# A change to a kernel

A Trainium2 kernel in raw Bass. Each change is traced through the code before it is run; then its result is given, and at the end why.

## The inputs

From the reference program:

~~~python
kernel_name = 'mk_decoder_preln_d1_seqx_r4_9d57a5'
~~~

The reference program's inputs, by name, type and shape:

~~~text
x: float32 [8, 256, 1024]
ctx_4096: float32 [8, 256, 1024]
L0_attn_Win: float32 [128, 1024]
L0_attn_bin: float32 [128]
L0_attn_ln1_w: float32 [4, 128]
L0_attn_ln1_b: float32 [4, 128]
L0_attn_phz_re: float32 [4, 128]
L0_attn_phz_im: float32 [4, 128]
L0_attn_lc_re: float32 [4, 128]
L0_attn_lc_im: float32 [4, 128]
L0_attn_sc_lin: float32 [4, 128]
L0_attn_ln2_w: float32 [4, 128]
L0_attn_ln2_b: float32 [4, 128]
L0_attn_W1: float32 [4, 512, 128]
L0_attn_b1: float32 [4, 512]
L0_attn_W2: float32 [4, 128, 512]
L0_attn_b2: float32 [4, 128]
L0_attn_lnl_w: float32 [128]
L0_attn_lnl_b: float32 [128]
L0_attn_Wout: float32 [1024, 128]
L0_attn_bout: float32 [1024]
L0_xattn_conv_w: float32 [1, 2, 7]
L0_xattn_bn_gamma: float32 [1]
L0_xattn_bn_beta: float32 [1]
L0_ffn_gate_w: float32 [1024, 8]
L0_ffn_expert_w: float32 [8, 1024, 1024]
~~~

## The kernel

This version passes the check below. Parts that the changes do not touch are left out, as marked.

~~~python
from contextlib import ExitStack
import concourse.bass as bass
from concourse import mybir
F32 = mybir.dt.float32
I32 = mybir.dt.int32
U32 = mybir.dt.uint32
BF16 = mybir.dt.bfloat16
ALU = mybir.AluOpType
ACT = mybir.ActivationFunctionType
AX = mybir.AxisListType
ds = bass.ds
P = 128
# ... lines 13 to 19 left out
def decoder_kernel(nc, x, ctx_map, w_in, b_in, ln1_w, ln1_b, phz_re, phz_im, lc_re, lc_im, sc_lin, ln2_w, ln2_b,
                   w1, b1, w2, b2, lnl_w, lnl_b, w_out, b_out, conv_w, bn_gamma, bn_beta, gate_w, expert_w, out):
    B, S, D = x.shape
    DM = w_in.shape[0]
    NL = ln1_w.shape[0]
    FF = w1.shape[1]
    E = gate_w.shape[1]
    N = B * S
    NT = N // P
    KD = D // P
    FT = FF // P
    CW = BANK
    CH = N // CW
# ... lines 33 to 51 left out
    with ctx:
# ... lines 53 to 65 left out
        bank = [ctx.enter_context(nc.psum_tensor(f"bank{i}", [P, BANK], F32)) for i in range(8)]
        ident = sb("ident", [P, P])
        ones = sb("ones", [P, P])
# ... lines 69 to 94 left out
        w1raw = in_t(FF).rearrange("p (t m) -> p t m", t=FT)
# ... lines 96 to 175 left out
        def products(pe, t):
            for n in range(2):
# ... lines 178 to 181 left out
                nc.tensor.matmul(to, yn[:, t * P:(t + 1) * P], wout_t[:, cols], start=True, stop=False)
                nc.tensor.matmul(to, b_rows, b_part[:, cols], start=False, stop=False)
                pe.wait_ge(x_in[t % RQ], IN_EMBED + (t // RQ) * 16 + 16)
                nc.tensor.matmul(to, ident[:, :], X[:, t, cols], start=False, stop=True).then_inc(o2_mm, 1)
        def rows(act, t):
            for n in range(2):
                hold(act, o2_mm, 2 * t + n + 1)
                nc.scalar.copy(X[:, t, n * BANK:(n + 1) * BANK], bank[2 + 2 * (t % 2) + n][:, :]).then_inc(x1_done, 1)
        VISITS = NL * CH
        FINAL = VISITS + CH
        QUICK = 2
        WINDOW = 8 * QUICK
        LOW, HIGH = -0.5, 0.0
        AIM = KS - WINDOW / 2 + 0.5
        AIM_S = 2 * AIM - S
# ... lines 197 to 207 stand in the diff
            n = 1
            for d in shape:
                n *= d
            so += n
            assert so <= 8192
            names = "abcd"[:len(shape)]
            return Tf[:, so - n:so].rearrange(f"p ({' '.join(names)}) -> p {' '.join(names)}", **dict(zip(names, shape)))
        cT = [Xf[:, 8192 + b * KD * S:8192 + (b + 1) * KD * S].rearrange("p (k s) -> p k s", k=KD) for b in range(KEPT - 1)] + [in_sel(KD, S)]
        tabf = tab.rearrange("p k l s -> p (k l s)")
        finf = fin[:, :, :].rearrange("p a n -> p (a n)")
        ROOMS = [[Xf[:, 2 * D:3 * D], Xf[:, 3 * D:4 * D]], [tabf[:, 0:D], tabf[:, D:2 * D]], [win_t.rearrange("p k m -> p (k m)"), finf]]
        def cin(b, h):
            return ROOMS[0 if b < 2 else 1 + b % 2][h]
        RING = KD
        Mw = M[:, :, :].rearrange("p k n -> p (k n)").bitcast(F32)
# ... lines 223 to 226 left out
        e_stat, e_mean, e_ve, e_rt, e_bc, e_bcs, e_h = (sem(n) for n in ("e_stat", "e_mean", "e_ve", "e_rt", "e_bc", "e_bcs", "e_h"))
# ... lines 228 to 232 left out
        w = in_sel(2, HT, S)
        w1s = [in_sel(FF) for _ in range(2)]
        w2c = [in_sel(FT, P) for _ in range(2)]
        cs = [in_sel(P) for _ in range(2)]
        b1f = [in_sel(FT) for _ in range(2)]
# ... lines 238 to 252 left out
        hid = Xf[:, 0:2 * FT * CW].rearrange("p (q t n) -> p q t n", q=2, t=FT)
# ... lines 254 to 256 left out
        BC1, BC2, ZB, OB, HD, SMALL, TURN = 0, 1, 2, 3, (4, 5), 6, 7
# ... lines 258 to 261 left out
        sq2, var2, ve2, rt2, bc2, yn2 = (sem(n) for n in ("sq2", "var2", "ve2", "rt2", "bc2", "yn2"))
        act1, a_turn, b_turn, scanned, a_back, b_back, z_mm, h_mid = (sem(n) for n in ("act1", "a_turn", "b_turn", "scanned", "a_back", "b_back", "z_mm", "h_mid"))
        hid_mm, hid_act, o_mm, h_out = (sem(n) for n in ("hid_mm", "hid_act", "o_mm", "h_out"))
        def chunk(buf, v):
            return buf[:, (v % CH) * CW:(v % CH + 1) * CW]
        def by_seq(buf, v):
            return chunk(buf, v).rearrange("p (b s) -> p b s", b=BPC)
        def par(v, k):
            return layer_par[:, v // CH, k:k + 1]
# ... lines 271 to 278 left out
        def batch_at(s, after):
            b, h = divmod(s - FIRST - after, 2)
            return (b, h) if 0 <= b < B else (None, h)
        def starts(s, after):
            b, h = batch_at(s, after)
            return b if h == 0 else None
        def prepared(s):
            p, step = divmod(s + 3, CH)
            return [(0, 0), (0, 1), (0, 2)] if s == -2 else [(p, step)] if 0 < p < NL and step < 3 else []
        with nc.Block() as block:
            @block.sync
            def _(sp):
# ... lines 291 to 323 left out
                sp.dma_start(bout_b, b_out.rearrange("(a d) -> a d", a=1).to_broadcast([P, D])).then_inc(ld_bout, 16)
# ... lines 325 to 331 left out
                sp.dma_start(convw[:, :], conv_w.rearrange("a c j -> a (c j)").to_broadcast([P, 2 * TAPS])).then_inc(ld_misc, 16)
                sp.dma_start(bn_gb[:, 0:1], bn_gamma.rearrange("(a d) -> a d", a=1).to_broadcast([P, 1])).then_inc(ld_misc, 16)
                sp.dma_start(bn_gb[:, 1:2], bn_beta.rearrange("(a d) -> a d", a=1).to_broadcast([P, 1])).then_inc(ld_misc, 16)
# ... lines 335 to 345 left out
                sp.wait_ge(o_mm, VISITS)
# ... lines 347 to 349 left out
            def _(pool):
# ... lines 351 to 358 left out
                def doubled(m):
                    cb = c_m.unsqueeze(2).to_broadcast([P, NL, m])
                    sb_ = s_m.unsqueeze(2).to_broadcast([P, NL, m])
# ... lines 362 to 382 left out
                def power(v, ve_done, done):
                    pool.wait_ge(ve_done, v + 1)
                    g.tensor_tensor(rs[:, v % CH, :], ve[:, v % CH, :], neg_half[:, 0:TPC], ALU.pow).then_inc(done, 1)
                def turn_in(v):
                    hold(pool, act1, v + 1)
                    g.tensor_tensor(by_seq(b_buf, v), by_seq(yn, v), sin_t[:, v // CH:v // CH + 1, :].to_broadcast([P, BPC, S]), ALU.mult).then_inc(b_turn, 1)
                def turn_out(v):
                    hold(pool, scanned, v + 1)
                    g.tensor_tensor(by_seq(b_buf, v), by_seq(b_buf, v), sin_t[:, v // CH:v // CH + 1, :].to_broadcast([P, BPC, S]), ALU.mult).then_inc(b_back, 1)
                def first_thresholds(b):
                    e = b % 2
                    pool.wait_ge(c_mean, b * KD + KD)
                    chain(dev[e], mv_c[:, :, 1], pos_half[:, 0:KD], ALU.pow)
                    chain(t_lo[e], dev[e], c_low, ALU.mult)
                    chain(t_lo[e], t_lo[e], mv_c[:, :, 0], ALU.subtract)
                    chain(width[e], dev[e], c_width, ALU.mult)
                    chain(t_hi[e], t_lo[e], width[e], ALU.add)
                    chained(t0_set)
                def third_threshold(b):
                    e = b % 2
                    pool.wait_ge(s0_sum, b * (2 * KD) + 2 * KD)
                    chain(rise[e], s_hi[e], s_lo[e], ALU.subtract)
                    chain(inv[e], rise[e], rise[e], ALU.mult)
                    chain(inv[e], inv[e], c_one, ALU.add)
                    chain(inv[e], inv[e], c_inv, ALU.pow)
                    chain(inv[e], inv[e], rise[e], ALU.mult)
                    chain(miss[e], c_aim, s_lo[e], ALU.subtract)
                    chain(miss[e], miss[e], width[e], ALU.mult)
                    chain(miss[e], miss[e], inv[e], ALU.mult)
                    chain(t_1[e], t_lo[e], miss[e], ALU.add)
                    chained(t1_set)
                def other_end(b):
                    e = b % 2
                    pool.wait_ge(s1_sum, b * KD + KD)
                    hold(pool, sel_pool, n_chain[0])
                    g.tensor_scalar(side[e], s_1[e], AIM_S, None, ALU.is_le).then_inc(sel_pool, 1)
                    n_chain[0] += 1
                    chain(rise[e], rise[e], side[e], ALU.mult)
                    chain(rise[e], rise[e], s_lo[e], ALU.add)
                    chain(rise[e], rise[e], s_1[e], ALU.subtract)
                    chain(width[e], width[e], side[e], ALU.mult)
                    chain(width[e], width[e], t_lo[e], ALU.add)
                    chain(width[e], width[e], t_1[e], ALU.subtract)
                def last_threshold(b):
                    e = b % 2
                    chain(inv[e], rise[e], rise[e], ALU.mult)
                    chain(inv[e], inv[e], c_one, ALU.add)
                    chain(inv[e], inv[e], c_inv, ALU.pow)
                    chain(rise[e], rise[e], inv[e], ALU.mult)
                    chain(rise[e], rise[e], width[e], ALU.mult)
                    chain(miss[e], c_aim, s_1[e], ALU.subtract)
                    chain(miss[e], miss[e], rise[e], ALU.mult)
                    chain(t_2[e], t_1[e], miss[e], ALU.add)
                    chained(t2_set)
                g.memset(ident[:, :], 0.0).then_inc(const_ready, 1)
                g.memset(ones[:, :], 1.0).then_inc(const_ready, 1)
# ... lines 439 to 444 left out
                g.affine_select(out=ident[:, :], in_=ident[:, :], compare_op=ALU.not_equal, fill=1.0, base=0,
# ... lines 446 to 456 left out
                g.iota(io_part, [[0, 1]], base=0, channel_multiplier=1).then_inc(const_ready, 1)
                g.memset(cos_t[:, :, 0:1], 1.0)
                g.memset(sin_t[:, :, 0:1], 0.0).then_inc(tab_pool, 1)
                pool.wait_ge(set_dve, 17)
                g.tensor_tensor(tmp[:, 8, :], tmp[:, 6, :], pos_half[:, 0:NL], ALU.pow).then_inc(set_pool, 1)
                g.tensor_tensor(tmp[:, 9, :], tmp[:, 6, :], neg_half[:, 0:NL], ALU.pow).then_inc(set_pool, 1)
                for dst, val in ((c_low, LOW), (c_width, HIGH - LOW), (c_one, 1.0), (c_aim, AIM_S), (c_inv, -1.0)):
                    ins = g.memset(dst, val)
                ins.then_inc(sel_pool, 1)
                pool.wait_ge(set_dve, 20)
                for s in range(FIRST, SLOTS_END):
                    if 0 <= s + 4 < CH:
                        power_x(s + 4)
                    if s < -1:
                        for m in range(*((0, 4), (4, 7), (7, 8))[s + 4]):
# ... lines 472 to 494 stand in the diff
                def turn_free():
                    for done, n in in_turn[0]:
                        pe.wait_ge(done, n)
                def variance(v, first, done):
                    for i in range(TPC):
                        mm = nc.tensor.matmul(var_at(v, first)[:, i:i + 1], chunk(sq, v)[:, i * P:(i + 1) * P], inv_col[:, :], start=True, stop=True)
                    mm.then_inc(done, 1)
                def spread(v, to, done):
                    for i in range(TPC):
                        mm = nc.tensor.matmul(bank[to][:, i * P:(i + 1) * P], rs[:, v % CH, i:i + 1].to_broadcast([P, P]), ident[:, :], start=True, stop=True)
                    mm.then_inc(done, 1)
                def var_first(v):
                    pe.wait_ge(sq1, v + 1)
                    if v >= 1:
                        pe.wait_ge(ve1, v)
                    if 3 <= v < VISITS + 3:
                        pe.wait_ge(ve2, v - 2)
                    if v >= 1:
                        pe.wait_ge(b1_set, min(max(v - 2, 0) // CH, NL - 1) + 1)
# ... lines 514 to 518 left out
                    else:
                        pe.wait_ge(wo_set, 4)
                    spread(v, BC1, bc1)
                def var_second(v):
                    pe.wait_ge(sq2, v + 1)
                    pe.wait_ge(ve1, v + 3)
                    variance(v, False, var2)
                def spread_second(v):
                    pe.wait_ge(rt2, v + 1)
                    if v >= 1:
                        pe.wait_ge(yn2, v)
                    spread(v, BC2, bc2)
                def z(v):
                    pe.wait_ge(cs_set, v // CH + 1)
                    pe.wait_ge(a_back, v + 1)
# ... lines 534 to 539 stand in the diff
                    pe.wait_ge(w1_s, v // CH + 1)
                    pe.wait_ge(yn2, v + 1)
                    for t in range(FT):
                        if v * FT + t >= 2:
                            pe.wait_ge(hid_act, v * FT + t - 1)
                        nc.tensor.matmul(bank[HD[t % 2]][:, :], w1s[v // CH % 2][:, t * P:(t + 1) * P], chunk(yn, v), start=True, stop=True).then_inc(hid_mm, 1)
                def back(v, first, last):
                    if first == 0:
                        pe.wait_ge(w2_set, v // CH + 1)
                        if v >= 1:
                            pe.wait_ge(h_out, v)
                        pe.wait_ge(h_mid, v + 1)
                        nc.tensor.matmul(bank[OB][:, :], ident[:, :], chunk(H, v), start=True, stop=False)
                    for t in range(first, last):
                        pe.wait_ge(hid_act, v * FT + t + 1)
                        mm = nc.tensor.matmul(bank[OB][:, :], w2c[v // CH % 2][:, t, :], hid[:, v % 2, t, :], start=False, stop=(t == FT - 1))
                    if last == FT:
                        mm.then_inc(o_mm, 1)
                def fill(b, n):
# ... lines 559 to 562 left out
                    for k in (2 * n, 2 * n + 1):
                        for h in range(CT):
                            mm = nc.tensor.transpose(bank[TURN][:, (k % 2) * S + h * P:(k % 2) * S + (h + 1) * P],
                                                     cin(b, h)[:, k * P:(k + 1) * P], ident[:, :])
                    mm.then_inc(ctx_tp, 1)
                    in_turn[0] = [(ctx_set, 4 * b + n + 1)]
                def prepare(p, step):
                    if step == 0:
                        pe.wait_ge(w1_in, p * 16 + 16)
                        turn_free()
                        for t in range(FT):
                            mm = nc.tensor.transpose(bank[TURN][:, t * P:(t + 1) * P], w1raw[:, t, :], ident[:, :])
                        mm.then_inc(w1_tp, 1)
                        in_turn[0] = [(w1_u, p + 1), (w1_s, p + 1)]
                    if step == 1:
                        pe.wait_ge(w2_in, p * 16 + 16)
                        turn_free()
                        for t in range(FT):
                            mm = nc.tensor.matmul(bank[TURN][:, t * P:(t + 1) * P], w2raw[:, t * P:(t + 1) * P], center[:, :], start=True, stop=True)
                        mm.then_inc(w2_tp, 1)
                        in_turn[0] = [(w2_set, p + 1)]
                    if step == 2:
                        pe.wait_ge(w1_u, p + 1)
                        pe.wait_ge(ve1 if p == 0 else ve2, max(CH * p, 1))
# ... lines 587 to 598 stand in the diff
                        if t >= 1:
                            pe.wait_ge(emb_tpev, 2 * t + h - 1)
                        for j in range(4):
                            k = 4 * h + j
                            mm = nc.tensor.transpose(bank[HD[h]][:, j * P:(j + 1) * P], x_row(t)[:, k * P:(k + 1) * P], ident[:, :])
                        mm.then_inc(emb_tp, 1)
                def embedded(t):
                    q, u = divmod(t, TPC)
                    if u == 0 and q > 0:
                        pe.wait_ge(e_h, q)
                    pe.wait_ge(emb_tpev, 2 * t + 2)
                    for k in range(KD):
                        mm = nc.tensor.matmul(bank[OB][:, u * P:(u + 1) * P], win_t[:, k, :], x_t[t % 2][:, k, :], start=(k == 0), stop=(k == KD - 1))
                    mm.then_inc(emb_mm, 1)
                def embed(q):
# ... lines 614 to 619 left out
                    if q > 0:
                        pe.wait_ge(e_bcs, q)
# ... lines 622 to 624 left out
                nc.tensor.transpose(bank[0][:, 0:59], rows_raw[0:59, :], ident[0:59, 0:59]).then_inc(set_pe, 1)
# ... lines 626 to 633 left out
                pe.wait_ge(set_act, 2)
                for s in range(FIRST, SLOTS_END):
                    b0, h0 = batch_at(s, 0)
                    if 0 <= s + 4 < CH:
                        embed(s + 4)
                    if s == -4:
                        pe.wait_ge(ld_wout, 16)
                        pe.wait_ge(set_dve, 30)
                        for t in range(KD):
                            mm = nc.tensor.transpose(bank[t // 4][:, (t % 4) * P:(t % 4 + 1) * P], wo_raw[:, t * P:(t + 1) * P], ident[:, :])
                        mm.then_inc(wo_tp, 1)
                    if s == -3:
                        pe.wait_ge(wo_set, 2)
                        for n in range(2):
                            mm = nc.tensor.matmul(bank[n][:, :], block_par[:, 2:3].to_broadcast([P, P]), wo_t[:, n * BANK:(n + 1) * BANK], start=True, stop=True)
# ... lines 649 to 656 stand in the diff
                        back(s - 1, 0, 2)
                    if 0 <= s < VISITS:
                        var_second(s)
                    if 0 <= s - 1 < VISITS:
# ... lines 661 to 679 stand in the diff
                pe.wait_ge(b_split, 12)
                for t in range(EARLY):
                    products(pe, t)
                pe.wait_ge(off_set, 4)
                turn_free()
                nc.tensor.matmul(bank[TURN][:, 0:1], ones[:, :], off_any[:, 0:1], start=True, stop=True).then_inc(off_mm, 1)
            @block.scalar
            def _(act):
                a = nc.scalar
                def square(v, done):
                    a.activation(chunk(sq, v), chunk(H, v), ACT.Square).then_inc(done, 1)
                def last(v):
                    act.wait_ge(o_mm, v + 1)
                    a.activation(chunk(sq, v), bank[OB][:, :], ACT.Square, bias=par(v, B2)).then_inc(sq1, 1)
                    a.activation(chunk(H, v), bank[OB][:, :], ACT.Identity, bias=par(v, B2)).then_inc(h_out, 1)
# ... lines 695 to 697 left out
                def hidden(v):
                    act.wait_ge(b1_set, v // CH + 1)
                    for t in range(FT):
                        if v >= 2:
                            act.wait_ge(o_mm, v - 1)
                        act.wait_ge(hid_mm, v * FT + t + 1)
                        a.activation(hid[:, v % 2, t, :], bank[HD[t % 2]][:, :], ACT.Silu, bias=b1f[v // CH % 2][:, t:t + 1]).then_inc(hid_act, 1)
# ... lines 705 to 710 left out
                def count(b, at, sums, done, first, last):
                    for i in range(first, last):
                        out_ = unread[:, i, :] if b == 0 and done is not s2_sum else signs(b, i)
                        a.activation(out_, tile_y(b, i), ACT.Sign, bias=at[b % 2][:, i:i + 1], accum_out=sums[b % 2][:, i:i + 1]).then_inc(done, 1)
                def count_low(b, first, last):
                    hold(act, t0_set, b + 1)
                    count(b, t_lo, s_lo, s0_sum, first, last)
                def count_high(b, first, last):
                    hold(act, s0_sum, b * (2 * KD) + KD + first)
                    count(b, t_hi, s_hi, s0_sum, first, last)
                def count_third(b, first, last):
                    hold(act, t1_set, b + 1)
                    hold(act, s0_sum, b * (2 * KD) + 2 * KD)
                    count(b, t_1, s_1, s1_sum, first, last)
                def count_last(b, first, last):
                    hold(act, t2_set, b + 1)
                    hold(act, s1_sum, b * KD + KD)
                    if b >= 2:
                        hold(act, picked, 4 * (b - 1))
                    count(b, t_2, s_2, s2_sum, first, last)
                def prepare(p, step):
# ... lines 732 to 736 left out
                    if step == 1:
                        if p >= 2:
                            hold(act, o_mm, (p - 1) * CH)
                        act.wait_ge(w2_tp, p + 1)
                        a.copy(w2c[p % 2].rearrange("p t m -> p (t m)"), bank[TURN][:, :]).then_inc(w2_set, 1)
                def x_copies(q):
                    for t in range(q * TPC, (q + 1) * TPC):
                        for h in range(2):
# ... lines 745 to 747 left out
                            a.copy(x_t[t % 2][:, 4 * h:4 * h + 4, :], bank[HD[h]][:, :].rearrange("p (k n) -> p k n", k=4)).then_inc(emb_tpev, 1)
                    act.wait_ge(e_bc, q + 1)
                    a.copy(chunk(sq, q), bank[ZB][:, :]).then_inc(e_bcs, 1)
# ... lines 751 to 754 left out
                a.activation(layer_par[:, :, RHO], tmp[:, 10, :], ACT.Tanh).then_inc(set_act, 1)
                for s in range(FIRST, SLOTS_END):
                    b0, h0 = batch_at(s, 0)
                    if 0 <= s + 4 < CH:
                        x_copies(s + 4)
                    if s == -4:
                        act.wait_ge(wo_tp, 1)
                        for n in range(2):
                            a.copy(wo_t[:, n * BANK:(n + 1) * BANK], bank[n][:, :]).then_inc(wo_ev, 1)
                    if s < 0:
                        if 0 <= s + 2:
                            silu(s + 2)
                        copies(b0, 2 * h0)
                        act.wait_ge(emb_ev, s + 5)
                        square(s + 4, sq1)
# ... lines 770 to 811 stand in the diff
                        last(s - 1)
                    if b0 is not None:
                        copies(b0, 2 * h0 + 1)
                for t in range(EARLY):
                    rows(act, t)
            @block.vector
            def _(dve):
                v_ = nc.vector
                def turn_in(v):
                    hold(dve, act1, v + 1)
                    v_.tensor_tensor(by_seq(a_buf, v), by_seq(yn, v), cos_t[:, v // CH:v // CH + 1, :].to_broadcast([P, BPC, S]), ALU.mult).then_inc(a_turn, 1)
                def scan(v):
                    if v == 0:
                        dve.wait_ge(set_act, 3)
                    dve.wait_ge(a_turn, v + 1)
                    dve.wait_ge(b_turn, v + 1)
                    rho = par(v, RHO).to_broadcast([P, S])
# ... lines 829 to 833 left out
                def turn_out(v):
                    hold(dve, scanned, v + 1)
                    v_.tensor_tensor(by_seq(a_buf, v), by_seq(a_buf, v), cos_t[:, v // CH:v // CH + 1, :].to_broadcast([P, BPC, S]), ALU.mult).then_inc(a_back, 1)
                def middle(v):
                    dve.wait_ge(z_mm, v + 1)
                    v_.tensor_tensor(chunk(H, v), chunk(H, v), bank[ZB][:, :], ALU.add).then_inc(h_mid, 1)
                def plus_eps(v, first, var_done, done):
                    dve.wait_ge(var_done, v + 1)
                    v_.tensor_scalar(ve[:, v % CH, :], var_at(v, first), EPS, None, ALU.add).then_inc(done, 1)
                def scale(v, src, bc_done, done):
                    if v >= CH:
                        hold(dve, h_out, v - CH + 1)
                    dve.wait_ge(bc_done, v + 1)
                    v_.tensor_tensor(chunk(yn, v), chunk(H, v), bank[src][:, :], ALU.mult).then_inc(done, 1)
                def stats(b, h):
# ... lines 849 to 851 left out
                    for i in range(h * HT, (h + 1) * HT):
# ... lines 853 to 859 left out
                def without_under(b, h):
                    hold(dve, s2_sum, b * KD + (h + 1) * HT)
                    if b > 0:
                        hold(dve, round_max, (2 * b + h - 1) * 2 * HT)
                    ks = slice(h * HT, (h + 1) * HT)
                    v_.scalar_tensor_tensor(w[:, h, :, :], signs(b, ks), -FLT_MAX, tile_y(b, ks), ALU.mult, ALU.min).then_inc(w_set, 1)
                def greatest(b, h, r):
                    if r == 0:
                        hold(dve, w_set, 2 * b + h + 1)
                        if b >= 2:
                            hold(dve, picked, (b - 1) * 4)
                    else:
                        hold(dve, round_rep, (2 * b + h + 1) * HT)
                    for i in range(HT):
                        v_.max(top16[b % 2][:, h * HT + i, r * 8:(r + 1) * 8], w[:, h, i, :]).then_inc(round_max, 1)
                def taken(b, h):
                    hold(dve, round_max, (2 * b + h) * 2 * HT + HT)
                    for i in range(HT):
                        v_.match_replace(w[:, h, i, :], top16[b % 2][:, h * HT + i, 0:8], w[:, h, i, :], -FLT_MAX).then_inc(round_rep, 1)
                def pick(b):
                    e = b % 2
                    n = 4 * b
                    if b >= 1:
                        hold(dve, masked_out, (b - 1) * KD)
                    v_.tensor_scalar(rank[e], s_2[e], -0.5, float(KS - S // 2), ALU.mult, ALU.add).then_inc(picked, 1)
                    hold(dve, picked, n + 1)
                    v_.tensor_tensor(chosen, iota_lane[:, 0:WINDOW].unsqueeze(1).to_broadcast([P, KD, WINDOW]),
                                     rank[e].unsqueeze(2).to_broadcast([P, KD, WINDOW]), ALU.is_equal).then_inc(picked, 1)
                    hold(dve, picked, n + 2)
                    hold(dve, round_max, (2 * b + 2) * 2 * HT)
                    v_.tensor_tensor(chosen, chosen, top16[e], ALU.mult).then_inc(picked, 1)
                    hold(dve, picked, n + 3)
                    v_.tensor_reduce(thr[e], chosen, AX.X, ALU.add).then_inc(picked, 1)
                def mask(b, h):
                    hold(dve, picked, 4 * b + 4)
                    hold(dve, w_set, 2 * b + 2)
                    for i in range(h * HT, (h + 1) * HT):
                        v_.tensor_scalar(signs(b, i), tile_y(b, i), thr[b % 2][:, i:i + 1], 0.0, ALU.is_le, ALU.add,
                                         accum_out=m_cnt[:, b * KD + i:b * KD + i + 1]).then_inc(masked_out, 1)
# ... lines 899 to 917 left out
                def prepare(p, step):
                    if step == 0:
                        if p >= 2:
                            dve.wait_ge(hid_mm, (p - 1) * CH * FT)
                        dve.wait_ge(w1_tp, p + 1)
                        v_.tensor_scalar(w1s[p % 2], bank[TURN][:, :], layer_par[:, p, LN2W:LN2W + 1], None, ALU.mult).then_inc(w1_s, 1)
                        if p >= 2:
                            dve.wait_ge(z_mm, (p - 1) * CH)
                        v_.tensor_scalar(cs[p % 2], center[:, :], layer_par[:, p, SCL:SCL + 1], None, ALU.mult).then_inc(cs_set, 1)
                    if step == 2:
                        if p >= 2:
                            dve.wait_ge(hid_act, (p - 1) * CH * FT)
                        dve.wait_ge(b1_mm, p + 1)
                        v_.tensor_tensor(b1f[p % 2], bank[SMALL][:, 32:32 + FT], layer_par[:, p, B1:B1 + FT], ALU.add).then_inc(b1_set, 1)
# ... lines 932 to 946 left out
                def embedded(q):
                    dve.wait_ge(emb_mm, q * TPC + TPC)
                    dve.wait_ge(e_bcs, q + 1)
# ... lines 950 to 965 left out
                link(v_.tensor_scalar(center[:, :], ident[:, :], -1.0 / P, None, ALU.add))
                dve.wait_ge(set_pe, 1)
                link(v_.tensor_copy(layer_par[:, :, 0:6], bank[0][:, 0:24].rearrange("p (k l) -> p l k", k=6)))
                link(v_.tensor_copy(layer_par[:, :, B1:B1 + FT], bank[0][:, 40:56].rearrange("p (l t) -> p l t", l=NL)))
# ... lines 970 to 1004 left out
                link(v_.tensor_tensor(t_re, t_re, t_im, ALU.add))
                link(v_.scalar_tensor_tensor(layer_par[:, :, UI0], t_re, -1.0, t_rsq, ALU.mult, ALU.mult))
                dve.wait_ge(set_pe, 2)
                link(v_.tensor_copy(layer_par[:, :, B2], bank[1][:, 0:NL]))
                link(v_.tensor_copy(block_par[:, 0:1], bank[1][:, NL:NL + 1]))
                assert n_link[0] == 30
                link(v_.tensor_copy(iota_lane[:, :], io_lane))
                link(v_.tensor_copy(iota_slot[:, :], io_slot))
                link(v_.tensor_copy(rev_e[:, :, :], io_rev))
                link(v_.tensor_copy(step_t[:, :, :], io_step))
                link(v_.tensor_copy(tok1[:, :], io_tok))
                link(v_.tensor_copy(spare[:, :], io_spare))
                link(v_.tensor_scalar(io_part, io_part, 5, None, ALU.logical_shift_right))
                link(v_.tensor_copy(quarter[:, :], io_part))
# ... lines 1019 to 1025 stand in the diff
                        x_stats(s + 5)
                    if 0 <= s + 1 < VISITS:
                        turn_in(s + 1)
# ... lines 1029 to 1036 stand in the diff
                            means(b1)
# ... lines 1038 to 1060 stand in the diff
                        dve.wait_ge(wo_ev, 2)
                        for n in range(2):
                            v_.tensor_scalar(wout_t[:, n * BANK:(n + 1) * BANK], bank[n][:, :], block_par[:, 1:2], None, ALU.mult).then_inc(wo_set, 1)
                    if s == -3:
                        dve.wait_ge(bo_mm, 1)
                        dve.wait_ge(ld_bout, 16)
                        for n in range(2):
                            v_.tensor_tensor(bout_b[:, n * BANK:(n + 1) * BANK], bank[n][:, :], bout_b[:, n * BANK:(n + 1) * BANK], ALU.add).then_inc(wo_set, 1)
                    for p, step in prepared(s):
                        if p == 0 or step == 2:
                            prepare(p, step)
                    if 0 <= s < VISITS:
# ... lines 1073 to 1079 stand in the diff
                hold(dve, off_set, 1)
                v_.tensor_tensor(off, off, off, ALU.mult).then_inc(off_set, 1)
                hold(dve, off_set, 2)
                v_.tensor_reduce(off_one, off, AX.X, ALU.max).then_inc(off_set, 1)
                hold(dve, off_set, 3)
                v_.tensor_scalar(off_any, off_one, 0.25, None, ALU.is_gt).then_inc(off_set, 1)
                hold(dve, off_mm, 1)
                v_.tensor_copy(off_i[:, :], bank[TURN][:, 0:1]).then_inc(off_set, 1)
        free = TPC * D
        cin_all = Xf[:, free:free + CT * D].rearrange("p (h l) -> p h l", h=CT)
        WA = S + PADS
        w_all = Xf[:, free + CT * D:free + CT * D + KD * WA].rearrange("p (i s) -> p i s", i=KD)
        assert free + CT * D + KD * WA <= 3 * free
        top_all = Xf[:, 3 * free:3 * free + KD * 8].rearrange("p (i s) -> p i s", i=KD)
        all_in, all_tp, all_w, all_max, all_rep, all_mask = (sem(n) for n in ("all_in", "all_tp", "all_w", "all_max", "all_rep", "all_mask"))
        with nc.Block() as block:
# ... lines 1096 to 1104 left out
            def _(pe):
                missed = pe.value_load(off_i[0:1, 0:1], min_val=0, max_val=P)
                with pe.If(missed > 0):
                    with pe.Fori(0, B) as b:
                        pe.wait_ge(all_in, b * 16 + 16)
                        pe.wait_ge(all_w, b * 5 + 1)
                        for k in range(KD):
                            for h in range(CT):
                                mm = nc.tensor.transpose(bank[k // 2][:, (k % 2) * S + h * P:(k % 2) * S + (h + 1) * P],
                                                         cin_all[:, h, k * P:(k + 1) * P], ident[:, :])
# ... lines 1115 to 1158 left out
        def unit(buf, n):
            b, h = divmod(n, CT)
            return buf[:, h * KU:(h + 1) * KU, b * S:(b + 1) * S]
        def pool_at(i, n):
            b, h = divmod(n, CT)
# ... lines 1164 to 1260 left out
        def weighted(k, j):
            return nc.vector.tensor_tensor(of_prob[k][:, :, j, 0:SLOTS], at_slot[k][:, :, 0:SLOTS], piece[j][:, k, :].unsqueeze(2).to_broadcast([P, NT, SLOTS]), ALU.mult)
# ... lines 1263 to 1290 left out
        with nc.Block() as block:
# ... lines 1292 to 1326 left out
            def _(pe):
                def turned(t):
                    b, u = divmod(t, CT)
                    pe.wait_ge(ln_out, t + 1)
                    for j in range(KU):
                        if b > 0 and u == 0:
                            pe.wait_ge(t_set, (b - 1) * KD + 2 * j + 2)
                        for k in (2 * j, 2 * j + 1):
                            at = (k % 2) * S + u * P
                            mm = nc.tensor.transpose(bank[TB[j]][:, at:at + P], ring[u][:, k * P:(k + 1) * P], ident[:, :])
                        mm.then_inc(x1_tp, 1)
                for t in range(NT + LAG + 1):
# ... lines 1339 to 1344 left out
                    if NT - LAG <= t < NT + LAG - 1:
                        c, part = divmod(t - (NT - LAG), 2)
# ... lines 1347 to 1360 left out
                nc.tensor.matmul(bank[1][:, 0:2], ones[:, :], gsum[:, :], start=True, stop=True).then_inc(g_pe, 1)
                pe.wait_ge(g_dve, 6)
                nc.tensor.matmul(bank[6][:, 0:2], ones[:, :], gsum[:, :], start=True, stop=True).then_inc(g_pe, 1)
                first_part(pe, 2, KU, KD)
                first_part(pe, 3, 0, KU)
                def back(b):
                    for n in range(2):
                        wait_gated(pe, b, n)
                        for h in range(CT):
                            if b > 0:
                                pe.wait_ge(x2_done, 4 * (b - 1) + 2 * n + h + 1)
                            for j in range(KU):
                                mm = nc.tensor.transpose(bank[BACK[2 * h + n]][:, j * P:(j + 1) * P], T[:, n * KU + j, b * S + h * P:b * S + (h + 1) * P], ident[:, :])
                            mm.then_inc(back_mm, 1)
                def first_turned(c):
                    pe.wait_ge(p1_cp, c + 1)
                    for u in range(GROUP // P):
                        t = c * (GROUP // P) + u
                        mm = nc.tensor.transpose(bank[P1_BANK][:, t * E:(t + 1) * E], by_expert[c % 2][:, u * P:(u + 1) * P], ident[0:E, 0:E])
# ... lines 1380 to 1392 left out
                nc.tensor.matmul(bank[P1_BANK][:, NT * E:NT * E + E], ones[:, :], g_part, start=True, stop=True).then_inc(gs_mm, 1)
# ... lines 1394 to 1406 left out
                nc.tensor.matmul(bank[TOTAL][:, 0:E], ones[:, :], prefix[:, :, NT - 1], start=True, stop=True).then_inc(r_pe, 1)
                nc.tensor.matmul(bank[PLACE][:, 0:NT * E], upto_neg[:, :], flat(either), start=True, stop=False)
                nc.tensor.matmul(bank[PLACE][:, 0:NT * E], ones[:, :], flat(prefix), start=False, stop=True).then_inc(r_pe, 1)
# ... lines 1410 to 1422 left out
            def _(act):
# ... lines 1424 to 1429 left out
                def sums(n):
                    b, h = divmod(n, CT)
# ... lines 1432 to 1477 left out
                for k in range(QK):
                    a.copy(sel[:, k, :].rearrange("p (i b) -> p i b", i=QK), ident[:, k * QP:(k + 1) * QP].unsqueeze(1).to_broadcast([P, QK, QP])).then_inc(r_sel, 1)
                a.copy(lane_row, iota_lane[:, :]).then_inc(r_sel, 1)
                a.activation(tile_base, step_t[:, 0, :].unsqueeze(2).to_broadcast([P, NT, WIDE]), ACT.Copy, scale=float(QK)).then_inc(r_sel, 1)
# ... lines 1482 to 1486 left out
            def _(dve):
# ... lines 1488 to 1539 left out
                link(v.tensor_tensor(z[:, :, :], z[:, :, :], gmean[:, :].unsqueeze(2).to_broadcast([P, 2, KD * B]), ALU.subtract))
# ... lines 1541 to 1545 left out
                link(v.tensor_tensor(z[:, :, :], z[:, :, :], grs[:, :].unsqueeze(2).to_broadcast([P, 2, KD * B]), ALU.mult))
# ... lines 1547 to 1557 left out
                def over_e(ap):
                    return ap.unsqueeze(2).to_broadcast([P, NT, E])
                def over_t(ap):
                    return ap.unsqueeze(1).to_broadcast([P, NT, E])
# ... lines 1562 to 1631 left out
                route(v.tensor_tensor(full[:, :, :], step_t[:, :, :], bank[TOTAL][:, 0:E].unsqueeze(2).to_broadcast([P, E, NT]), ALU.is_lt))
                route(v.tensor_reduce(need[:, :], full[:, :, :], AX.X, ALU.add))
                route(v.tensor_tensor_scan(end, ones[:, 0:E], need[:, :], 0.0, ALU.mult, ALU.add))
                dve.wait_ge(r_pe, 2)
                route(v.scalar_tensor_tensor(place[:, :, :], begin.unsqueeze(1).to_broadcast([P, NT, E]), float(P),
                                             bank[PLACE][:, 0:NT * E].rearrange("p (e t) -> p t e", e=E), ALU.mult, ALU.add))
                route(v.tensor_tensor(hot[:, :, :, :], hot[:, :, :, :], place[:, :, :].unsqueeze(1).to_broadcast([P, 2, NT, E]), ALU.mult))
# ... lines 1639 to 1644 left out
                for k in range(2):
                    route(v.tensor_tensor(at_slot[k][:, :, 0:SLOTS], iota_slot[:, :].unsqueeze(1).to_broadcast([P, NT, SLOTS]),
                                          slot_i[:, k, :].unsqueeze(2).to_broadcast([P, NT, SLOTS]), ALU.is_equal))
# ... lines 1648 to 1683 left out
        with nc.Block() as block:
# ... lines 1685 to 1778 left out
            def _(dve):
# ... lines 1780 to 1801 left out
                weigh(dve, v.tensor_tensor(past[:, :, :], iota_slot[:, :].unsqueeze(1).to_broadcast([P, E, SLOTS]),
                                      end.unsqueeze(2).to_broadcast([P, E, SLOTS]), ALU.is_ge))
# ... lines 1804 to 1874 left out
~~~

## The check

Each version is built for the chip and then run in the instruction-level simulator with its race detector on. The run must end, and the outputs must be finite and agree with the reference within bounds. A version can fail by a data race, a semaphore race, a deadlock, NaN or inf, wrong values, a read of memory that it has not written, or a refusal by the build. The simulator fills memory that was never written with NaN and refuses most reads of bytes that still belong to an earlier tile. The race detector takes semaphore waits and drains, with what follows from them, as order. Queue order serves between TensorE's matmuls and transposes, except in the row-tile case below; on another engine it does not order a compute instruction's write after an earlier compute instruction's read, whatever the distance. It also counts as data races, when nothing orders them, two engines on one PSUM bank and 32-partition quadrant, reads included; two matmuls from different row tiles of one tiling mode into one bank and quadrant; and two Pool instructions in which different Q7 cores both read or both write the same 16 partitions, the cores being counted from each operand's start partition. A wait on an engine's compute instruction covers its earlier compute instructions. Most reads of SBUF or PSUM bytes last written under another tensor's name are refused, padding included.

## Change 1, to the kernel above

~~~diff
--- before.py
+++ after.py
@@ -197,11 +197,8 @@
         FIRST = -4
         HT = KD // 2
         KEPT = 5
-        SLOTS_END = FIRST + 2 * B + 7
+        SLOTS_END = FIRST + 2 * B + 9
         assert SLOTS_END >= FINAL - 2
-        def masking(s):
-            b, h = divmod(s - FIRST - 8, 2)
-            return [] if not 0 <= b < B else [(b, 0), (b, 1)] if b == B - 1 else [(b, h)]
         so = 0
         def in_sel(*shape):
             nonlocal so
@@ -472,23 +469,21 @@
                             doubled(1 << m)
                     if 0 <= s + 2 < FINAL:
                         power(s + 2, ve1, rt1)
-                    if s >= 0 and starts(s, 2) is not None:
-                        first_thresholds(starts(s, 2))
+                    if s > 0 and starts(s, 4) is not None:
+                        third_threshold(starts(s, 4))
+                    if starts(s, 5) is not None:
+                        other_end(starts(s, 5))
+                        last_threshold(starts(s, 5))
                     if 0 <= s + 1 < VISITS:
                         turn_out(s + 1)
                     if 0 <= s < VISITS:
                         power(s, ve2, rt2)
-                    if starts(s, 4) is not None:
-                        other_end(starts(s, 4))
-                        last_threshold(starts(s, 4))
-                    if s > 0 and starts(s, 3) is not None:
-                        third_threshold(starts(s, 3))
                     if 0 <= s + 2 < VISITS:
                         turn_in(s + 2)
-                    if s < 0 and starts(s, 2) is not None:
+                    if s == 0:
+                        third_threshold(0)
+                    if starts(s, 2) is not None:
                         first_thresholds(starts(s, 2))
-                    if s < 0 and starts(s, 3) is not None:
-                        third_threshold(starts(s, 3))
             @block.tensor
             def _(pe):
                 in_turn = [[]]
@@ -534,6 +529,8 @@
                     pe.wait_ge(b_back, v + 1)
                     if v >= 1:
                         pe.wait_ge(h_mid, v)
+                    else:
+                        pe.wait_ge(e_bcs, CH)
                     nc.tensor.matmul(bank[ZB][:, :], cs[v // CH % 2], chunk(a_buf, v), start=True, stop=False)
                     nc.tensor.matmul(bank[ZB][:, :], cs[v // CH % 2], chunk(b_buf, v), start=False, stop=True).then_inc(z_mm, 1)
                 def hidden(v):
@@ -587,12 +584,6 @@
                         for t in range(FT):
                             mm = nc.tensor.matmul(bank[SMALL][:, 32 + t:33 + t], w1u[:, t * P:(t + 1) * P], layer_par[:, p, LN2B:LN2B + 1], start=True, stop=True)
                         mm.then_inc(b1_mm, 1)
-                dense = ones[:, :].bitcast(BF16).unsqueeze(1).to_broadcast([P, 2, 2 * P])
-                def keep_busy(s, n):
-                    if 0 <= s - 1 < VISITS:
-                        pe.wait_ge(hid_act, s * FT)
-                        for i in range(n):
-                            nc.tensor.matmul(bank[HD[0]][:, :].rearrange("p (a n) -> p a n", a=2), ident[:, :].bitcast(BF16)[:, 0:P], dense, start=(i == 0), stop=(i == n - 1))
                 def x_turned(t):
                     pe.wait_ge(x_in[t % RING], (t // RING) * 16 + 16)
                     for h in range(2):
@@ -649,8 +640,6 @@
                         mm.then_inc(bo_mm, 1)
                     if 0 <= s - 1 < VISITS:
                         hidden(s - 1)
-                    if 0 <= s < VISITS:
-                        z(s)
                     if 0 <= s + 2 < FINAL:
                         spread_first(s + 2)
                     if 0 <= s - 1 < VISITS:
@@ -661,19 +650,18 @@
                         back(s - 1, 2, FT)
                     if b0 is not None:
                         fill(b0, 2 * h0)
-                    keep_busy(s, 2)
                     for p, step in prepared(s):
                         if p > 0 and step == 2:
                             prepare(p, step)
                     if 0 <= s < VISITS:
                         spread_second(s)
-                    keep_busy(s, 3)
+                    if 0 <= s + 1 < VISITS:
+                        z(s + 1)
                     if b0 is not None:
                         fill(b0, 2 * h0 + 1)
                     for p, step in prepared(s):
                         if p == 0 or step < 2:
                             prepare(p, step)
-                    keep_busy(s, 2)
                     if 0 <= s + 3 < FINAL:
                         var_first(s + 3)
                 pe.wait_ge(yn1, FINAL)
@@ -770,42 +758,40 @@
                         copies(b0, 2 * h0 + 1)
                         for p, step in prepared(s):
                             prepare(p, step)
-                        if starts(s, 2) is not None:
-                            count_low(starts(s, 2), 0, KD)
                         if starts(s, 3) is not None:
-                            count_high(starts(s, 3), 0, KD)
+                            count_low(starts(s, 3), 0, KD)
                         continue
                     if s == 0:
                         act.wait_ge(h_mid, s + 1)
                         square(s, sq2)
-                        count_third(0, 0, KD)
+                        count_high(0, 0, KD)
                         silu(s + 2)
                         copies(b0, 2 * h0)
                         copies(b0, 2 * h0 + 1)
-                        count_low(1, 0, KD)
+                        count_third(0, 0, KD)
                         continue
                     if 0 <= s - 1 < VISITS:
                         hidden(s - 1)
+                    if 0 <= s < VISITS:
+                        act.wait_ge(h_mid, s + 1)
+                        square(s, sq2)
                     if starts(s, 3) is not None:
-                        count_high(starts(s, 3), 0, KD)
-                    if starts(s, 4) is not None:
-                        count_third(starts(s, 4), 0, KD)
+                        count_low(starts(s, 3), 0, KD)
+                    if starts(s, 6) is not None:
+                        count_last(starts(s, 6), 0, KD)
                     for p, step in prepared(s - 1):
                         if p > 0:
                             prepare(p, step)
-                    if 0 <= s < VISITS:
-                        act.wait_ge(h_mid, s + 1)
-                        square(s, sq2)
-                    if starts(s, 5) is not None:
-                        count_last(starts(s, 5), 0, HT)
-                    if starts(s, 2) is not None:
-                        count_low(starts(s, 2), 0, HT)
+                    if starts(s, 3) is not None:
+                        count_high(starts(s, 3), 0, HT)
+                    if starts(s, 4) is not None:
+                        count_third(starts(s, 4), 0, HT)
                     if 0 <= s + 2 < VISITS:
                         silu(s + 2)
-                    if starts(s, 5) is not None:
-                        count_last(starts(s, 5), HT, KD)
-                    if starts(s, 2) is not None:
-                        count_low(starts(s, 2), HT, KD)
+                    if starts(s, 3) is not None:
+                        count_high(starts(s, 3), HT, KD)
+                    if starts(s, 4) is not None:
+                        count_third(starts(s, 4), HT, KD)
                     if b0 is not None:
                         copies(b0, 2 * h0)
                     if 0 <= s - 1 < VISITS:
@@ -1019,7 +1005,8 @@
                 link(v_.tensor_scalar(later_t[:, :], step_t[:, :, :].rearrange("p e t -> p (e t)"), 0.0, None, ALU.is_gt))
                 for s in range(FIRST, SLOTS_END):
                     b1, h1 = batch_at(s, 1)
-                    b6, h6 = batch_at(s, 6)
+                    b7, h7 = batch_at(s, 7)
+                    b9, h9 = batch_at(s, 9)
                     if 0 <= s + 2 < FINAL:
                         plus_eps(s + 2, True, var1, ve1)
                     if 0 <= s + 5 < CH:
@@ -1029,8 +1016,10 @@
                     for p, step in prepared(s - 1):
                         if p > 0 and step == 0:
                             prepare(p, step)
-                    if b6 is not None:
-                        without_under(b6, h6)
+                    if b7 is not None:
+                        without_under(b7, h7)
+                    if 0 <= s < VISITS:
+                        middle(s)
                     if b1 is not None:
                         stats(b1, h1)
                         if h1 == 1:
@@ -1038,23 +1027,21 @@
                     if 0 <= s + 1 < VISITS:
                         scan(s + 1)
                     if 0 <= s < VISITS:
-                        middle(s)
-                    if b6 is not None:
-                        greatest(b6, h6, 0)
+                        plus_eps(s, False, var2, ve2)
+                    if b7 is not None:
+                        greatest(b7, h7, 0)
                     if 0 <= s + 2 < FINAL:
                         scale(s + 2, BC1, bc1, yn1)
                     if 0 <= s + 1 < VISITS:
                         turn_out(s + 1)
-                    for b, h in masking(s):
-                        mask(b, h)
-                    if 0 <= s < VISITS:
-                        plus_eps(s, False, var2, ve2)
-                    if b6 is not None:
-                        taken(b6, h6)
-                    if b6 is not None:
-                        greatest(b6, h6, 1)
-                        if h6 == 1:
-                            pick(b6)
+                    if b9 is not None:
+                        mask(b9, h9)
+                    if b7 is not None:
+                        taken(b7, h7)
+                    if b7 is not None:
+                        greatest(b7, h7, 1)
+                        if h7 == 1:
+                            pick(b7)
                     if 0 <= s + 4 < CH:
                         embedded(s + 4)
                     if s == -4:
@@ -1073,7 +1060,7 @@
                         scale(s, BC2, bc2, yn2)
                     if s in (0, 1):
                         taps(s)
-                    if s == 1:
+                    if s == 2:
                         split_bias()
                 hold(dve, masked_out, B * KD)
                 v_.tensor_scalar(off, m_cnt, -float(KC), None, ALU.add).then_inc(off_set, 1)
~~~

### Trace

1. The hunks, in order.
 - SLOTS_END grows by 2 and `masking` goes.
 - Pool: `third_threshold`, `other_end`, `last_threshold` and `first_thresholds` are reordered and delayed (sel_pool, t0/t1/t2_set).
 - PE: `z(0)` gains `pe.wait_ge(e_bcs, CH)` on bank ZB=2; `keep_busy` (bank HD[0]=4) goes; `z(s)` becomes `z(s + 1)` after `spread_second(s)`.
 - ACT: counts move about one slot later and `square` moves earlier (signs, unread, s0/s1/s2_sum).
 - DVE: offset 6 becomes 7 for `without_under`/`greatest`/`taken`/`pick`; masks use offset 9; `middle` and second `plus_eps` move earlier; `split_bias` moves from slot 1 to slot 2.

2. Constants. `(k % 2) * S` in a 512-column bank gives S=256 and BPC=2; `0:24` with k=6 gives NL=4; `40:56` gives FT=4. ROOMS, `4 * h + j` and TPC agree with D=1024, KD=8, HT=4, TPC=4. cT's four blocks of 2048 after 8192 fit X of 16384 floats, so N=2048, B=8, CH=4, VISITS=16, FINAL=20. SLOTS_END goes 19 to 21, so slots run -4..20. The assert 21>=18 holds.

3. Does every batch finish? For batch b: first thresholds at slot 2b-2, low and high at 2b-1 (high(0) at 0), third threshold and third count at 2b, `other_end`/`last_threshold` at 2b+1, last count at 2b+2, `without_under` at 2b+3 and 2b+4, pick at 2b+4, masks at 2b+5 and 2b+6. For b=7 the masks fall at 19 and 20, the last slot. `hold(dve, masked_out, B * KD)` gets its 64.

4. Is moving z a deadlock? PE slot s: z(s+1) waits a_back and b_back s+2, from `turn_out(s + 1)` on DVE and Pool in slot s. DVE before that needs z_mm s+1 (z(s), PE slot s-1), var2 s+1 and bc1 s+3. PE issues `var_second(s)` and `spread_first(s + 2)` before z(s+1). `scan(s + 1)` needs b_turn from Pool slot s-1. z also waits h_mid s+1, which is `middle(s)`, before `turn_out` on DVE. No cycle in a middle slot.

5. First trip, s=-1. z(0) waits a_back 1: DVE does turn_in(0), scan(0), scale(1) (bc1 from spread_first(1), earlier on PE), turn_out(0). cs_set 1 comes from slot -2. ZB is still in use by the embedding: ACT `a.copy(chunk(sq, q), bank[ZB][:, :])` reads it. The new wait e_bcs>=4 is met by x_copies(3), ACT's first work in slot -1, and embed(3) is PE's first work. It closes the bank conflict without a cycle. cs for layer p is made in DVE slot 4p-2 and used by z(4p) in PE slot 4p-1; overwriting cs[p%2] waits z_mm (p-1)*4.

6. Does z(s+1) overwrite ZB before `middle(s)` reads it? `if v >= 1: pe.wait_ge(h_mid, v)` with v=s+1 is exactly that middle. `middle` writes H chunk v after `scale(v, BC1)` read it: z_mm follows a_back, turn_in, act1 and yn1, so it is ordered by waits.

7. Removed `keep_busy` waited hid_act s*4. `back(s-1, 2, FT)` waits hid_act (s-1)*4+4, the same value and earlier. HD[0] reuse in `hidden` waits v*FT+t-1. Nothing is lost.

8. Bank SMALL. `var_second(s)` waits ve1 s+3, from the first DVE step of slot s. `var_first(s+3)` waits ve1 s+3 and ve2 s+1. `prepare(p, 2)` at slot 4p-1 waits ve2 4p, which is `plus_eps(s, ...)` of the same slot; its var2 precedes it on PE. No cycle, no bank overlap.

9. Slot 0 specials. ACT: square(0), count_high(0), silu(2), copies, count_third(0). count_third holds t1_set 1. Pool: power(2), turn_out(1), power(0), turn_in(2) (act1 3 from silu(2), before count_third), third_threshold(0) (s0_sum 16 after count_high), first_thresholds(1). No circular wait. count_high(0) holds s0_sum 8, made by count_low(0) in slot -1.

10. Later ACT/Pool exchanges. Slot 2m: count_last(m-1) holds t2_set m (Pool slot 2m-1); count_third(m) holds t1_set m+1, made by third_threshold(m) right after `power`, before Pool's turn_in(s+2), which needs silu(s+2) after the first half of count_third. Slot 2m-1: count_low(m) holds t0_set m+1, from Pool slot 2m-2; other_end(m-1) waits s1_sum 8m from ACT slot 2m-2. count_high with first=4 holds 16m+12: eight lows plus four highs. All are met.

11. Parity buffers. first_thresholds(b) rewrites t_lo and width at 2b-2, after last_threshold(b-2) at 2b-3, which had waited s1_sum. t_2[e] is rewritten at 2b+1; its reader count_last(b-2) is ACT slot 2b-2, and other_end(b) waited s1_sum of count_third(b), later on ACT, which covers it. s_lo and s_1 are rewritten only after t0_set/t1_set, chained behind the old readers. s_2 is guarded by `hold(act, picked, 4 * (b - 1))`; pick(b-2) sits at slot 2b against 2b+2.

12. cT with KEPT=5: copies of batch b+5 run at slots 2b+6 (tiles 0-3) and 2b+7 (tiles 4-7), assuming the modulus is KEPT; mask(b,0) is at 2b+5 and mask(b,1) at 2b+6. The wait inside `copies` is left out. Even so ACT's `act.wait_ge(h_mid, s + 1)` in slot 2b+6 follows DVE's whole slot 2b+5, and in slot 2b+7 the whole slot 2b+6. If `copies` waits for all eight masks, DVE reaches mask(b,1) in slot 2b+6 without anything ACT does after the copies. Both readings close.

13. top16, w, thr: `without_under` holds (2b+h-1)*8 of round_max; `greatest` holds picked (b-1)*4; `pick(b)` holds masked_out (b-1)*8, complete at slot 2b+2 against 2b+4. Scratch signs(b,i) is written serially under s0_sum and s1_sum holds, and mask holds w_set 2b+2.

14. mv_c: first_thresholds(b) now ends Pool slot 2b-2, while stats(b+1,0) is DVE slot 2b-1. In the older order rt2 followed it for s>=0; now an explicit wait in `stats` or `means` would order it, and those lines are left out. For batch 0 (slot -2) the older code also ran it last, with no rt2 behind it. A t0_set wait there adds no cycle: Pool's slot 2b-2 end depends only on ACT and DVE work of that slot.

15. ACT `prepare(p, 1)` frees TURN for the PE's fill in the same slot. Ahead of it now stand square(s) (h_mid from z(s), already issued) and count_low, both fed from slot s-1. No cycle. `split_bias` is later, and b_split 12 is awaited only after the PE loop in the printed lines; its buffers are left out.

16. Weighing: no printed line yields a cycle or an unordered pair. The riskiest new access is z(0) writing ZB during the embedding, closed by `pe.wait_ge(e_bcs, CH)`; next is the cT reuse, closed by h_mid. Residual risk lies in left-out lines for stats and split_bias. The forecast is a pass.

Verdict before the run: it passes the check (chance of passing: 81 in 100).

### Result

The version passed the check.

## Why change 1 passed

A near version failed with a data race:

~~~text
PsumBankConflict: PSUM bank conflict (core 0): PE WRITE(bank2) and the earlier Activation READ(bank2) both use PSUM bank 2, partitions 0-31, and nothing orders them: the earlier instruction is Activation instruction #53 and engine PE is only synchronized with Activation instructions through #52.
Prior Instruction I-2791 : ACT TensorCopy wait:S[e_bc]>=4 out=[dt.float32@nat_set+3584:[[4096, 128], [1, 512]]] in=[dt.float32@bank2_set:[[512, 128], [1, 512]]]  update:S[e_bcs]++1
[cut]
~~~

From that version to this one:

~~~diff
--- before.py
+++ after.py
@@ -530,4 +530,6 @@
                     if v >= 1:
                         pe.wait_ge(h_mid, v)
+                    else:
+                        pe.wait_ge(e_bcs, CH)
                     nc.tensor.matmul(bank[ZB][:, :], cs[v // CH % 2], chunk(a_buf, v), start=True, stop=False)
                     nc.tensor.matmul(bank[ZB][:, :], cs[v // CH % 2], chunk(b_buf, v), start=False, stop=True).then_inc(z_mm, 1)
~~~

Moving `z` from `z(s)` to `z(s + 1)` is the easiest place to break. `z(0)` now writes bank ZB (2) in slot -1, where the embedding still uses it: ACT runs `a.copy(chunk(sq, q), bank[ZB][:, :])` for q=3 in `x_copies(3)`. The other waits of `z(0)` do not cover that read. In the printed lines `a_back` reaches nothing on ACT later than the copy just before that read, and `h_mid` is skipped for v=0. `embedded` waits for `emb_tpev`, whose last increment comes from the ACT copy just before the ZB copy. That fits the message: PE is synchronized through #52, while the unordered read is #53, the copy that waits `e_bc>=4` and increments `e_bcs`.

The near version lacks only `pe.wait_ge(e_bcs, CH)`. With CH=4 the wait needs all four ZB copies. It cannot deadlock: `embed(3)` is issued first in the PE slot and `x_copies(3)` first in the ACT slot.

The rule that two engines on one bank and quadrant need an order, reads included, is in the PSUM skill page and in the message. In the earlier kernel `z(0)` ran in slot 0, after the slot -1 fills; their TURN waits on later ACT copies likely ordered it, but the opening lines of `fill` are left out. Later visits keep `pe.wait_ge(h_mid, v)`, which protects `middle`'s read.

The trace in hindsight. The forecast was right. Step 5 decided it: it named the ACT copy out of ZB, the count of 4 and the absence of a cycle, and the near run confirms the hazard. One phrase of step 1 is wrong, without effect on the verdict: not all counts move a slot later. `count_low` and `count_last` do, and so does `count_high(0)`, but `count_third` and the other `count_high` calls keep their slots, as the offsets in steps 3 and 10 show. Step 12 assumed the modulus of the cT buffers; step 13 took the placement of `signs` for granted; step 14 rested on left-out lines of `stats` and `means`; step 16 leaves `split_bias` to unseen buffers. The pass settles these for the checker's run, not for the chip. Step 5 did not say why the other waits of `z(0)` miss the last copy: `emb_tpev` stops one ACT instruction short of it.

To carry over. When a software-pipelined stage is moved one slot earlier, check its first trip against the prologue's last use of the same PSUM bank, and find a wait that reaches that very read, not the instruction before it.
